# A change to a kernel

A Trainium2 kernel in raw Bass. Each change is traced through the code before it is run; then its result is given, and at the end why.

## The inputs

From the reference program:

~~~python
kernel_name = 'mk_metaformer_d2_conv_nchw384_1a81e6'
~~~

The reference program's inputs, by name, type and shape:

~~~text
x: float32 [4, 384, 32, 32]
L0_conv_x_proj_weight: float32 [4, 44, 384]
L0_conv_dt_projs_weight: float32 [4, 384, 12]
L0_conv_dt_projs_bias: float32 [4, 384]
L0_conv_A_logs: float32 [1536, 16]
L0_conv_Ds: float32 [1536]
L0_conv_ln_weight: float32 [384]
L0_conv_ln_bias: float32 [384]
L0_ffn_c_fc_1: float32 [1536, 32]
L0_ffn_c_fc_2: float32 [1, 12]
L0_ffn_c_proj_1: float32 [32, 1536]
L0_ffn_c_proj_2: float32 [12, 1]
L1_conv_in_proj_w: float32 [1536, 384]
L1_conv_conv_w: float32 [768, 4]
L1_conv_conv_b: float32 [768]
L1_conv_x_proj_w: float32 [56, 768]
L1_conv_dt_proj_w: float32 [768, 24]
L1_conv_dt_proj_b: float32 [768]
L1_conv_A_log: float32 [768, 16]
L1_conv_D: float32 [768]
L1_conv_out_proj_w: float32 [384, 768]
L1_conv_ln_gamma: float32 [384]
L1_conv_ln_beta: float32 [384]
L1_ffn_gate_w: float32 [384, 4]
L1_ffn_gate_b: float32 [4]
L1_ffn_w1: float32 [4, 384, 1536]
L1_ffn_b1: float32 [4, 1536]
L1_ffn_w2: float32 [4, 1536, 384]
L1_ffn_b2: float32 [4, 384]
~~~

## The kernel

This version passes the check below. Parts that the changes do not touch are left out, as marked.

~~~python
from contextlib import ExitStack
import numpy as np
import concourse.bass as bass
import concourse.mybir as mybir
ALU = mybir.AluOpType
ACT = mybir.ActivationFunctionType
AX = mybir.AxisListType
F32 = mybir.dt.float32
F32R = mybir.dt.float32r
BF16 = mybir.dt.bfloat16
EXP_LN = "natural_log_exp_and_others"
P = 128
B, C, HH, WW = 4, 384, 32, 32
L = HH * WW
CT = C // P
HALF = 512
NH = L // HALF
# ... lines 18 to 24 left out
FF, RANK = 1536, 32
FT = FF // P
KR = C // RANK
E, HID = 4, 1536
HT = HID // P
SLICE = 3
SLICES = HT // SLICE
TT = L // P
VEC = {}
# ... lines 34 to 37 left out
    VEC[_name] = (_at, _at + _n)
    _at += _n
VEC_N = _at
def cols(c):
    return slice(c * HALF, (c + 1) * HALF)
# ... lines 43 to 51 left out
class Program:
    def __init__(self, nc, io):
        self.nc, self.io = nc, io
        self.last = None
    def clear_last(self, eng, stage):
        if self.last is not None:
            for s in self.last.all:
                eng.sem_clear(s)
        self.last = stage
def load_weights(p, m, st):
    nc, io = p.nc, p.io
    with nc.Block() as block:
        @block.sync
        def _(eng):
# ... lines 66 to 75 left out
            eng.dma_start(m.lowk[96:97 + R0, 0:K0 * C], io["dtw0"]).then_inc(st.big, 16)
            eng.dma_start(m.lowk[96:97 + R1, K0 * C:K0 * C + DI], io["dtw1"]).then_inc(st.big, 16)
            eng.dma_start(m.fc2[:, :, :], io["proj1"]).then_inc(st.kron, 16)
            eng.dma_start(m.w1x[:, :, :], io["w1x"]).then_inc(st.big, 16)
            eng.wait_ge(st.big, 16 * 4)
            p.clear_last(eng, st)
        @block.vector
        def _(eng):
            eng.memset(m.eps5[:, :], 1e-5).then_inc(st.own, 1)
            eng.memset(m.eps6[:, :], 1e-6).then_inc(st.own, 1)
            eng.wait_ge(st.small, 16 * 7)
            for kt in range(CT):
                a = VEC["c2"][0] + kt
                eng.tensor_scalar(m.kin[:, kt, :], m.kmask[:, kt, :], m.vec[:, a:a + 1], None,
                                  ALU.mult).then_inc(st.own, 1)
            eng.tensor_tensor(m.kout[0:2 * RANK, :], m.emask[0:2 * RANK, :], m.c2p[0:2 * RANK, :],
                              ALU.mult).then_inc(st.own, 1)
            eng.wait_ge(st.kron, 16)
            eng.tensor_copy(m.proj1[:, :, 0:RANK], m.fc2[:, :, :]).then_inc(st.split, 1)
            eng.wait_ge(st.split, 1)
            eng.tensor_tensor(m.proj1[:, :, RANK:2 * RANK], m.fc2[:, :, :], m.proj1[:, :, 0:RANK].bitcast(F32),
                              ALU.subtract).then_inc(st.own, 1)
            eng.wait_ge(st.exped, 2)
            eng.tensor_scalar(m.A0[:, :], m.A0[:, :], -1.0, None, ALU.mult).then_inc(st.own, 1)
            eng.tensor_scalar(m.A1[:, :], m.A1[:, :], -1.0, None, ALU.mult).then_inc(st.own, 1)
            d = m.vec[:, VEC["D0"][0]:VEC["D0"][1]].rearrange("p (k t) -> p t k", t=CT)
            eng.tensor_reduce(m.Dsum[:, :], d, AX.X, ALU.add).then_inc(st.own, 1)
        @block.scalar
        def _(eng):
# ... lines 105 to 111 stand in the diff
        def _(eng):
            p.clear_last(eng, st)
# ... lines 114 to 119 stand in the diff
                if load is not None:
                    eng.wait_ge((st.loaded0, st.loaded1)[c], 16)
                for k in range(CT):
                    mm = eng.matmul(ps[:, c, :], m.mean_mat[:, :], src[:, k, cols(c)], start=k == 0, stop=k == CT - 1)
                mm.then_inc(st.mean, 1)
            for c in range(NH):
                eng.wait_ge(st.squared, c + 1)
                for k in range(CT):
                    mm = eng.matmul(ps[:, 2 + c, :], m.mean_mat[:, :], sq[:, k, cols(c)], start=k == 0, stop=k == CT - 1)
                mm.then_inc(st.variance, 1)
        @block.vector
        def _(eng):
            for c in range(NH):
                eng.wait_ge(st.mean, c + 1)
                eng.tensor_tensor(dst[:, :, cols(c)], src[:, :, cols(c)], over_tiles(ps[:, c, :]),
                                  ALU.subtract).then_inc(st.centred, 1)
            for c in range(NH):
                eng.wait_ge(st.rstd, c + 1)
                eng.wait_ge(st.centred, c + 1)
                eng.tensor_tensor(dst[:, :, cols(c)], dst[:, :, cols(c)], over_tiles(rstd[:, cols(c)]),
                                  ALU.mult).then_inc(st.normed, 1)
        @block.scalar
        def _(eng):
            eng.preload_act_table_set(EXP_LN)
            for c in range(NH):
                eng.wait_ge(st.centred, c + 1)
                eng.activation(sq[:, :, cols(c)], dst[:, :, cols(c)], ACT.Square).then_inc(st.squared, 1)
            for c in range(NH):
                eng.wait_ge(st.variance, c + 1)
                eng.activation(rstd[:, cols(c)], ps[:, 2 + c, :], ACT.Ln, bias=eps[:, :]).then_inc(st.logged, 1)
                eng.wait_ge(st.logged, c + 1)
                eng.activation(rstd[:, cols(c)], rstd[:, cols(c)], ACT.Exp, scale=-0.5).then_inc(st.rstd, 1)
def selective_scans(p, m, st, phases, load_ahead=None, turned=None):
    nc, ps, low = p.nc, m.ps, m.low
# ... lines 154 to 172 left out
    def row(ph, n):
# ... lines 174 to 176 left out
    with nc.Block() as block:
        @block.sync
        def _(eng):
            p.clear_last(eng, st)
            if load_ahead is not None:
                eng.wait_ge(st.scanned, SCAN0 + STEPS)
                load_ahead(eng, st.loaded)
                eng.wait_ge(st.loaded, 16)
        @block.tensor
        def _(eng):
            eng.sem_inc(st.summed, SUM0)
            def project(ph, c):
# ... lines 189 to 191 left out
                for k, src in enumerate(x.kts):
                    mm = eng.matmul(ps[0:96 + x.rank, c, :], x.wx(k), src[:, cols(c)],
                                    start=k == 0, stop=k == len(x.kts) - 1)
                mm.then_inc(st.projected, 1)
            def dt_product(ph, j):
# ... lines 197 to 199 left out
                for c in range(NH):
                    mm = eng.matmul(ps[:, bank + c, :], m.lowk[96:97 + x.rank, a:a + P],
                                    low[96:97 + x.rank, cols(c)], start=True, stop=True)
                mm.then_inc(st.dt, 1)
            def broadcast(ph, q, i, r):
# ... lines 205 to 207 left out
                for c in range(NH):
                    mm = eng.matmul(ps[:, c, :], lhs.to_broadcast([96, P]), parts(ph)[0:96, cols(c)],
# ... lines 210 to 217 left out
            def add(ph, q, i, j, first=False, last=False):
# ... lines 219 to 223 left out
                for c in range(NH):
                    mm = eng.matmul(ps[:, 2 * j + 2 + c, :], m.ident[:, :], m.prod[:, j, cols(c)],
# ... lines 226 to 233 left out
            def turn_out(ph, n):
                q, i = n // 2, n % 2
                ahead = row(ph, n + 2)
# ... lines 237 to 276 left out
        def _(eng):
# ... lines 278 to 291 left out
            def evacuate(ph, q, i, r):
                ring, used, first = ((m.Bb, st.dbu, DBU0), (m.Cb, st.prod, PROD0))[r]
# ... lines 294 to 327 left out
            def ahead(ph, at):
# ... lines 329 to 419 left out
        def _(eng):
# ... lines 421 to 431 left out
            def delta(ph, j):
                slot = ph % 2
# ... lines 434 to 444 left out
            def weigh(ph, q, s):
                j = s % CT
                if j == 0:
                    eng.wait_ge(st.evacuated, q * 4 + (ph * 2 * N + 2 * (s // CT) + 2 + EVAC0))
                eng.wait_ge(st.scanned, q * 6 + (ph * STEPS + s + 1 + SCAN0))
                eng.wait_ge(st.summed, q * 6 + (ph * STEPS + s + 1))
                eng.tensor_tensor(m.prod[:, j, :], m.h[:, j, :], m.Cb[:, s // CT, :], ALU.mult).then_inc(st.prod, 1)
# ... lines 452 to 501 left out
        def _(eng):
            p.clear_last(eng, st)
        @block.scalar
        def _(eng):
            for k in range(CT):
                w, b = VEC["ln_w"][0] + k, VEC["ln_b"][0] + k
                eng.activation(y[:, k, :], y[:, k, :], ACT.Gelu, bias=m.vec[:, b:b + 1],
                               scale=m.vec[:, w:w + 1]).then_inc(st.gelu, 1)
        @block.vector
        def _(eng):
            for k in range(CT):
                eng.wait_ge(st.gelu, k + 1)
                eng.tensor_tensor(m.x[:, k, :], m.x[:, k, :], y[:, k, :], ALU.add).then_inc(st.added, 1)
def kron_ffn(p, m, st, u, w_in):
    nc, ps = p.nc, m.ps
    SLOTS = 4
    HRING = 4
    hid = m.prod[:, 0:2, :].rearrange("p a (b n) -> p (a b) n", n=HALF)
    z, g, h_hi, h_lo, w_up = m.kron_z, m.Bb[:, 1, :], m.kron_h_hi, m.kron_h_lo, m.kron_up
    raw = m.big[:, 0:2, :].rearrange("p a n -> p (a n)")[0:3 * RANK, 0:FF]
    with nc.Block() as block:
        @block.sync
        def _(eng):
            p.clear_last(eng, st)
            eng.dma_start(raw, p.io["fc1"]).then_inc(st.raw, 16)
            eng.dma_start(w_in, p.io["w_in"]).then_inc(st.loaded, 16)
            eng.wait_ge(st.loaded, 16)
        @block.tensor
        def _(eng):
            for c in range(NH):
                for k in range(CT):
                    mm = eng.matmul(ps[0:3 * RANK, c, :], m.kin[:, k, :], u[:, k, cols(c)], start=k == 0, stop=k == CT - 1)
                mm.then_inc(st.narrow, 1)
            def up(s):
                c, f = s // FT, s % FT
                if s == 0:
                    eng.wait_ge(st.w_up, 2)
                if f == 0:
                    eng.wait_ge(st.z, 2 * (c + 1))
                if s >= SLOTS:
                    eng.wait_ge(st.gelu, s - SLOTS + 1)
                eng.matmul(ps[:, 2 + s % SLOTS, :], w_up[0:3 * RANK, f * P:(f + 1) * P],
                           z[0:3 * RANK, cols(c)], start=True, stop=True).then_inc(st.up, 1)
            def down(s):
                c, f = s // FT, s % FT
                eng.wait_ge(st.split, s + 1)
                eng.matmul(ps[0:2 * RANK, 6 + c, :], m.proj1[:, f, :], h_hi[:, s % HRING, :], start=f == 0, stop=False,
                           skip_group_check=True)
                eng.matmul(ps[0:2 * RANK, 6 + c, :], m.proj1[:, f, :], h_lo[:, s % HRING, :], start=False,
                           stop=f == FT - 1, skip_group_check=True).then_inc(st.down, 1)
            def widen(c):
                eng.wait_ge(st.g, c + 1)
                for k in range(CT):
                    s = c * CT + k
                    if s >= 2:
                        eng.wait_ge(st.added, s - 1)
                    eng.matmul(ps[:, s % 2, :], m.kout[0:2 * RANK, k * P:(k + 1) * P], g[0:2 * RANK, cols(c)],
                               start=True, stop=True).then_inc(st.wide, 1)
            up(0)
            up(1)
            for s in range(NH * FT):
                if s + 2 < NH * FT:
                    up(s + 2)
                down(s)
            for c in range(NH):
                widen(c)
        @block.scalar
        def _(eng):
            for s in range(NH * FT):
# ... lines 571 to 577 stand in the diff
            eng.tensor_copy(w_up[0:3 * RANK, :], raw).then_inc(st.w_up, 1)
            eng.wait_ge(st.w_up, 1)
            eng.tensor_tensor(w_up[2 * RANK:3 * RANK, :], raw[2 * RANK:3 * RANK, :],
                              w_up[2 * RANK:3 * RANK, :].bitcast(F32), ALU.subtract).then_inc(st.w_up, 1)
            for c in range(NH):
                eng.wait_ge(st.narrow, c + 1)
                eng.tensor_copy(z[0:3 * RANK, cols(c)], ps[0:3 * RANK, c, :]).then_inc(st.z, 1)
                eng.wait_ge(st.z, 2 * c + 1)
                eng.tensor_tensor(z[RANK:2 * RANK, cols(c)], ps[RANK:2 * RANK, c, :],
# ... lines 587 to 596 stand in the diff
                eng.wait_ge(st.down, (c + 1) * FT)
                eng.tensor_copy(g[0:2 * RANK, cols(c)], ps[0:2 * RANK, 6 + c, :]).then_inc(st.g, 1)
            for c in range(NH):
                for k in range(CT):
                    s = c * CT + k
                    eng.wait_ge(st.wide, s + 1)
                    eng.tensor_tensor(m.x[:, k, cols(c)], m.x[:, k, cols(c)], ps[:, s % 2, :], ALU.add).then_inc(st.added, 1)
def in_projection(p, m, st, w_in, u, xin, z):
    nc, ps = p.nc, m.ps
    SETS = 4
    acc = m.dBu
    with nc.Block() as block:
        @block.sync
        def _(eng):
            p.clear_last(eng, st)
        @block.tensor
        def _(eng):
            for f in range(2 * DT1):
                if f >= SETS:
                    t = (f - SETS) // 2
                    eng.wait_ge(st.silu_z if f % 2 else st.tap, t + 1 if f % 2 else TAPS * (t + 1))
                w = (f // 2) * P + (DI if f % 2 else 0)
                for c in range(NH):
                    for k in range(CT):
                        mm = eng.matmul(ps[:, 2 * (f % SETS) + c, :], w_in[:, k, w:w + P], u[:, k, cols(c)],
                                        start=k == 0, stop=k == CT - 1)
                mm.then_inc(st.product, 1)
# ... lines 624 to 641 left out
        def _(eng):
            for t in range(DT1):
                f = 2 * t + 1
                eng.wait_ge(st.product, f + 1)
                eng.activation(z[:, t, :].rearrange("p (c n) -> p c n", c=NH), ps[:, 2 * (f % SETS):2 * (f % SETS) + 2, :],
                               ACT.Silu).then_inc(st.silu_z, 1)
                eng.wait_ge(st.tap, TAPS * (t + 1))
                eng.activation(xin[:, t, :], acc[:, t % 3, :], ACT.Silu).then_inc(st.silu_x, 1)
def out_projection(p, m, st, w_out, y, z, out):
    nc, ps = p.nc, m.ps
    with nc.Block() as block:
        @block.sync
        def _(eng):
            p.clear_last(eng, st)
        @block.tensor
        def _(eng):
            for f in range(CT):
                for c in range(NH):
                    for k in range(DT1):
                        if f == 0 and c == 0:
                            eng.wait_ge(st.gated, k + 1)
                        mm = eng.matmul(ps[:, 2 * f + c, :], w_out[:, k, f * P:(f + 1) * P], z[:, k, cols(c)],
                                        start=k == 0, stop=k == DT1 - 1)
                mm.then_inc(st.product, 1)
        @block.vector
        def _(eng):
            for t in range(DT1):
                eng.tensor_tensor(z[:, t, :], z[:, t, :], y[:, t, :], ALU.mult).then_inc(st.gated, 1)
        @block.scalar
        def _(eng):
            for f in range(CT):
                eng.wait_ge(st.product, f + 1)
                eng.activation(out[:, f, :].rearrange("p (c n) -> p c n", c=NH), ps[:, 2 * f:2 * f + 2, :],
                               ACT.Copy).then_inc(st.copied, 1)
def affine_residual(p, m, st, y):
    with p.nc.Block() as block:
        @block.sync
        def _(eng):
            p.clear_last(eng, st)
        @block.vector
        def _(eng):
            for k in range(CT):
                g, b = VEC["gamma"][0] + k, VEC["beta"][0] + k
                eng.tensor_scalar(y[:, k, :], y[:, k, :], m.vec[:, g:g + 1], m.vec[:, b:b + 1], ALU.mult,
                                  ALU.add).then_inc(st.scaled, 1)
# ... lines 687 to 758 stand in the diff
        return eng.matmul(out_ap, w_lo, x_hi, start=False, stop=stop, skip_group_check=True)
    with nc.Block() as block:
# ... lines 761 to 789 stand in the diff
                e, s, u = i // SLICES, i % SLICES, i * UNITS + v
                t = s * SLICE + v // NH
                b = VEC["b1"][0] + e * HT + t
                eng.wait_ge(st.hidden, u + 1)
                if u >= RING:
                    eng.wait_ge(st.h_split, u - RING + 1)
                eng.activation(g.hid[:, u % RING, :], ps[:, 6 + u % 2, :], ACT.Gelu,
                               bias=m.vec[:, b:b + 1]).then_inc(st.gelu, 1)
            def high(i):
                slot = i % 2
                eng.wait_ge(st.got[slot], 32 * (i // 2 + 1))
                for raw, hi in ((g.raw1, g.w1_hi), (g.raw2, g.w2_hi)):
                    if i >= 2:
# ... lines 803 to 863 stand in the diff
                mm.then_inc(st.rows, 1)
            def up(i, v):
                slot, u = i % 2, i * UNITS + v
# ... lines 867 to 876 stand in the diff
                                g.u_hi[:, k, cols(c)], g.u_lo[:, k, cols(c)], k == 0, k == CT - 1)
                mm.then_inc(st.hidden, 1)
            def down(i, v):
                e, s, slot, u = i // SLICES, i % SLICES, i % 2, i * UNITS + v
                t, c = v // NH, v % NH
                if e and s == 0 and v < NH:
                    eng.wait_ge(st.weighed, (e - 1) * CT * NH + (v + 1) * CT)
                eng.wait_ge(st.h_split, u + 1)
                for f in range(CT):
                    w = slice(f * P, (f + 1) * P)
                    mm = passes(eng, ps[:, 2 * f + c, :], g.w2_hi[:, slot, t, w], g.w2_lo[:, slot, t, w],
# ... lines 888 to 903 stand in the diff
        banks = ctx.enter_context(nc.psum_tensor("banks", [P, 8, HALF], F32))
        resident = tensors(nc, ctx, [
                ("x", [P, CT, L], F32), ("vec", [P, VEC_N], F32), ("ident", [P, P], F32), ("mean_mat", [P, P], F32),
                ("pick", [P, BC], BF16), ("eps5", [P, 1], F32), ("eps6", [P, 1], F32), ("Dsum", [P, CT], F32),
                ("kin", [P, CT, 3 * RANK], F32), ("kout", [P, C], F32), ("A0", [P, K0 * N * CT], F32),
                ("A1", [P, N * DT1], F32), ("w0x", [P, K0, CT, 96 + R0], F32), ("lowk", [P, K0 * C + DI], F32),
                ("proj1", [P, FT, 2 * RANK], F32R), ("w1x", [P, DT1, 96 + R1], F32)])
        def stage(name, *signals):
            return semaphores(nc, ctx, name, *signals)
        s_load = stage("load", "small", "alog", "kron", "big", "split", "own", "exped")
        ln = ("loaded0", "loaded1", "mean", "centred", "squared", "variance", "logged", "rstd", "normed")
        s_norm = [stage("norm_a", *ln), stage("norm_b", *ln)]
        s_scan = stage("scan", "projected", "ones", "first", "low", "left", "second", "third", "parts", "dt", "capped",
# ... lines 917 to 928 stand in the diff
            m = Named(ps=banks, **resident, **tensors(nc, once, [
                ("kmask", [P, CT, 3 * RANK], F32), ("emask", [P, C], F32), ("c2p", [P, C], F32),
                    ("fc2", [P, FT, RANK], F32)]))
            load_weights(p, m, s_load)
        with nc.Block() as block:
            @block.sync
            def _(eng):
                p.clear_last(eng, None)
        p.last = s_moe
        with nc.Fori(0, B) as b:
            x_in = io["x"][b]
            with ExitStack() as conv:
                m = Named(ps=banks, **resident, **tensors(nc, conv, [
# ... lines 942 to 945 left out
                def scan_tensors(stack, layer):
                    made = tensors(nc, stack, [
                        (f"dA{layer}", [P, CT, L], F32), (f"dBu{layer}", [P, CT, L], F32),
                        (f"parts{layer}", [P, 2, L], BF16), (f"low{layer}", [P, L], F32)])
                    return Named(m, **{name[:-1]: t for name, t in made.items()})
                rstd = m.Cb[:, 0, :]
# ... lines 952 to 964 left out
                def direction(k, take):
                    src = ut if k % 2 else u
                    return Named(project=True, kts=[src[:, t, :] for t in range(CT)], wx=lambda t: m.w0x[:, k, t, :],
                                 rank=R0, dt_at=k * C, u=lambda j: src[:, j, :],
# ... lines 969 to 986 left out
                def group(t0):
                    def take_group(eng, j, y):
                        t, d = t0 + j, VEC["D1"][0] + t0 + j
                        eng.scalar_tensor_tensor(out=xin[:, t, :], in0=xin[:, t, :], scalar=m.vec[:, d:d + 1], in1=y,
                                                 op0=ALU.mult, op1=ALU.add).then_inc(s_scan.taken, 1)
                    return Named(project=t0 == 0, kts=[xin[:, t, :] for t in range(DT1)], wx=lambda t: m.w1x[:, t, :],
                                 rank=R1, dt_at=K0 * C + t0 * P, u=lambda j: xin[:, t0 + j, :],
                                 A=m.A1, a_at=t0 * N, reverse=False, take=take_group, after=False)
                selective_scans(p, ms, s_scan, [group(CT * i) for i in range(GROUPS1)],
                                load_ahead=lambda eng, done: eng.dma_start(w_out, p.io["w_out"]).then_inc(done, 16))
                out_projection(p, m, s_out, w_out, xin, z, m.h)
                layer_norm(p, m, s_norm[0], m.h, m.h, m.prod, rstd, m.eps5)
                affine_residual(p, m, s_aff, m.h)
            with ExitStack() as moe:
                SL = SLICE * P
                m = Named(ps=banks, **resident)
                g = Named(**tensors(nc, moe, [
                        ("un", [P, CT, L], F32),
                        ("u_hi", [P, CT, L], F32R), ("u_lo", [P, CT, L], F32R),
                        ("raw1", [P, 2, CT, SL], F32), ("raw2", [P, 2, SLICE, C], F32),
                        ("w1_hi", [P, 2, CT, SL], F32R), ("w1_lo", [P, 2, CT, SL], F32R),
                        ("w2_hi", [P, 2, SLICE, C], F32R), ("w2_lo", [P, 2, SLICE, C], F32R),
                        ("hid", [P, 3, HALF], F32), ("h_hi", [P, 3, HALF], F32R), ("h_lo", [P, 3, HALF], F32R),
# ... lines 1010 to 1024 stand in the diff
            def _(eng):
                p.clear_last(eng, None)
def kernel(**inputs):
    import concourse.bacc as bacc
    import ml_dtypes
    from concourse.bass_utils import run_bass_kernel_spmd
    a = {k: np.asarray(v) for k, v in inputs.items()}
    def rows(v, t):
        return v.reshape(t, P, *v.shape[1:]).swapaxes(0, 1)
    wx0 = a["L0_conv_x_proj_weight"]
    bc = wx0[:, R0:]
    wx0 = np.concatenate([bc, bc, bc, wx0[:, :R0]], axis=1).transpose(2, 0, 1)
# ... lines 1037 to 1039 left out
    vec = {
        "D0": a["L0_conv_Ds"].reshape(K0 * CT, P).T,
        "D1": a["L1_conv_D"].reshape(DT1, P).T,
        "conv_w": rows(a["L1_conv_conv_w"], DT1).reshape(P, -1), "conv_b": a["L1_conv_conv_b"].reshape(DT1, P).T,
# ... lines 1044 to 1050 left out
    block = np.arange(C)[:, None] // KR == np.arange(RANK)[None]
    arrays = {
# ... lines 1053 to 1057 left out
        "kmask": rows(np.tile(block.astype(np.float32), (1, 3)), CT),
# ... lines 1059 to 1075 left out
    io = {n[:-3]: nc.dram_tensor(n, v.shape, mybir.dt.from_np(v.dtype), kind="ExternalInput").ap()
# ... lines 1077 to 1082 left out
~~~

## The check

Each version is built for the chip and then run in the instruction-level simulator with its race detector on. The run must end, and the outputs must be finite and agree with the reference within bounds. A version can fail by a data race, a semaphore race, a deadlock, NaN or inf, wrong values, a read of memory that it has not written, or a refusal by the build. The simulator fills memory that was never written with NaN and refuses most reads of bytes that still belong to an earlier tile. The race detector takes semaphore waits and drains, with what follows from them, as order. Queue order serves between TensorE's matmuls and transposes, except in the row-tile case below; on another engine it does not order a compute instruction's write after an earlier compute instruction's read, whatever the distance. It also counts as data races, when nothing orders them, two engines on one PSUM bank and 32-partition quadrant, reads included; two matmuls from different row tiles of one tiling mode into one bank and quadrant; and two Pool instructions in which different Q7 cores both read or both write the same 16 partitions, the cores being counted from each operand's start partition. A wait on an engine's compute instruction covers its earlier compute instructions. Most reads of SBUF or PSUM bytes last written under another tensor's name are refused, padding included.

## Change 1, to the kernel above

~~~diff
--- before.py
+++ after.py
@@ -105,7 +105,7 @@
             eng.wait_ge(st.alog, 32)
             eng.activation(m.A0[:, :], m.A0[:, :], ACT.Exp).then_inc(st.exped, 1)
             eng.activation(m.A1[:, :], m.A1[:, :], ACT.Exp).then_inc(st.exped, 1)
-def layer_norm(p, m, st, src, dst, sq, rstd, eps, load=None):
+def layer_norm(p, m, st, src, dst, sq, rstd, eps, load=None, fetch=None, aside=None):
     nc, ps = p.nc, m.ps
     with nc.Block() as block:
         @block.sync
@@ -114,6 +114,12 @@
             if load is not None:
                 for c in range(NH):
                     eng.dma_start(src[:, :, cols(c)], load[:, :, cols(c)]).then_inc((st.loaded0, st.loaded1)[c], 16)
+            if fetch is not None:
+                fetch(eng)
+        @block.gpsimd
+        def _(eng):
+            if aside is not None:
+                aside(eng)
         @block.tensor
         def _(eng):
             for c in range(NH):
@@ -571,7 +577,10 @@
                 eng.wait_ge(st.up, s + 1)
                 if s >= HRING:
                     eng.wait_ge(st.split, s - HRING + 1)
-                eng.activation(hid[:, s % HRING, :], ps[:, 2 + s % SLOTS, :], ACT.Gelu).then_inc(st.gelu, 1)
+                eng.activation(hid[:, s % HRING, :], ps[:, 2 + s % SLOTS, :], ACT.Gelu).then_inc(st.whole, 1)
+                if s >= HRING:
+                    eng.wait_ge(st.down, s - HRING + 1)
+                eng.activation(h_hi[:, s % HRING, :], ps[:, 2 + s % SLOTS, :], ACT.Gelu).then_inc(st.gelu, 1)
         @block.vector
         def _(eng):
             eng.wait_ge(st.raw, 16)
@@ -587,10 +596,9 @@
                                   z[RANK:2 * RANK, cols(c)].bitcast(F32), ALU.subtract).then_inc(st.z, 1)
             for s in range(NH * FT):
                 eng.wait_ge(st.gelu, s + 1)
+                eng.wait_ge(st.whole, s + 1)
                 if s >= HRING:
                     eng.wait_ge(st.down, s - HRING + 1)
-                eng.tensor_copy(h_hi[:, s % HRING, :], hid[:, s % HRING, :]).then_inc(st.high, 1)
-                eng.wait_ge(st.high, s + 1)
                 eng.tensor_tensor(h_lo[:, s % HRING, :], hid[:, s % HRING, :], h_hi[:, s % HRING, :].bitcast(F32),
                                   ALU.subtract).then_inc(st.split, 1)
             for c in range(NH):
@@ -687,72 +695,39 @@
             for k in range(CT):
                 eng.wait_ge(st.scaled, k + 1)
                 eng.tensor_tensor(m.x[:, k, :], m.x[:, k, :], y[:, k, :], ALU.add).then_inc(st.added, 1)
-def gates(p, m, g, st, u):
+def expert_slice(p, g, st, eng, i):
+    e, s, slot = i // SLICES, i % SLICES, i % 2
+    w = SLICE * P
+    eng.dma_start(g.raw1[:, slot, :, :], p.io["w1"][:, e, :, s * w:(s + 1) * w]).then_inc(st.got[slot], 16)
+    eng.dma_start(g.raw2[:, slot, :, :], p.io["w2"][:, e, s * SLICE:(s + 1) * SLICE, :]).then_inc(st.got[slot], 16)
+def low_weights(g, st, eng, i):
+    slot = i % 2
+    eng.wait_ge(st.high, 2 * i + 2)
+    eng.wait_ge(st.got[slot], 32 * (i // 2 + 1))
+    for raw, hi, lo in ((g.raw1, g.w1_hi, g.w1_lo), (g.raw2, g.w2_hi, g.w2_lo)):
+        if i >= 2:
+            eng.wait_ge(st.down, (i - 1) * SLICE * NH)
+        eng.tensor_tensor(lo[:, slot, :, :], raw[:, slot, :, :], hi[:, slot, :, :].bitcast(F32),
+                          ALU.subtract).then_inc(st.split, 1)
+def first_slice(g, st, eng):
+    eng.memset(g.ones[:, :], 1.0).then_inc(st.ones, 1)
+    eng.wait_ge(st.ones, 1)
+    eng.wait_ge(st.got[0], 32)
+    eng.tensor_copy(g.w1_hi[:, 0, :, :], g.raw1[:, 0, :, :]).then_inc(st.high, 1)
+    eng.wait_ge(st.high, 1)
+    eng.tensor_copy(g.w2_hi[:, 0, :, :], g.raw2[:, 0, :, :]).then_inc(st.high, 1)
+    low_weights(g, st, eng, 0)
+def experts(p, m, g, st, out):
     nc, ps = p.nc, m.ps
+    UNITS = SLICE * NH
+    ALL = E * SLICES * UNITS
+    RING = 3
+    FIRST_ROW = 12
+    ROWS = E * NH
+    LEAD = 1
     gw = m.vec[:, VEC["gate_w"][0]:VEC["gate_w"][1]].rearrange("p (k e) -> p k e", e=E)
     gb = m.vec[:, VEC["gate_b"][0]:VEC["gate_b"][1]]
     pr, rank, t1, t2 = g.probs, g.rank, g.t1, g.t2
-    with nc.Block() as block:
-        @block.sync
-        def _(eng):
-            p.clear_last(eng, st)
-        @block.tensor
-        def _(eng):
-            for t in range(TT):
-                for k in range(CT):
-                    mm = eng.matmul(ps[:, 0, t * E:(t + 1) * E], u[:, k, t * P:(t + 1) * P], gw[:, k, :],
-                                    start=k == 0, stop=k == CT - 1)
-            mm.then_inc(st.scores, 1)
-        @block.scalar
-        def _(eng):
-            for k in range(CT):
-                eng.activation(g.u_hi[:, k, :], u[:, k, :], ACT.Copy).then_inc(st.high, 1)
-            eng.wait_ge(st.step, 3)
-            eng.activation(pr[:, :, :], pr[:, :, :], ACT.Exp).then_inc(st.exped, 1)
-        @block.gpsimd
-        def _(eng):
-            for k in range(CT):
-                eng.wait_ge(st.high, k + 1)
-                eng.tensor_tensor(g.u_lo[:, k, :], u[:, k, :], g.u_hi[:, k, :].bitcast(F32), ALU.subtract).then_inc(st.low, 1)
-        @block.vector
-        def _(eng):
-            n = [0]
-            def then(ins):
-                n[0] += 1
-                ins.then_inc(st.step, 1)
-                eng.wait_ge(st.step, n[0])
-            def each(ap):
-                return ap.unsqueeze(2).to_broadcast([P, TT, E])
-            eng.wait_ge(st.scores, 1)
-            then(eng.tensor_tensor(pr[:, :, :], ps[:, 0, 0:TT * E].rearrange("p (t e) -> p t e", e=E),
-                                   gb.unsqueeze(1).to_broadcast([P, TT, E]), ALU.add))
-            then(eng.tensor_reduce(t1[:, :], pr[:, :, :], AX.X, ALU.max))
-            then(eng.tensor_tensor(pr[:, :, :], pr[:, :, :], each(t1[:, :]), ALU.subtract))
-            eng.wait_ge(st.exped, 1)
-            then(eng.tensor_reduce(t1[:, :], pr[:, :, :], AX.X, ALU.add))
-            then(eng.reciprocal(t2[:, :], t1[:, :]))
-            then(eng.tensor_tensor(pr[:, :, :], pr[:, :, :], each(t2[:, :]), ALU.mult))
-            for e in range(E):
-                first = True
-                for o in range(E):
-                    if o == e:
-                        continue
-                    dst = rank[:, :, e] if first else t1[:, :]
-                    then(eng.tensor_tensor(dst, pr[:, :, o], pr[:, :, e], ALU.is_ge if o < e else ALU.is_gt))
-                    if not first:
-                        then(eng.tensor_tensor(rank[:, :, e], rank[:, :, e], t1[:, :], ALU.add))
-                    first = False
-            then(eng.tensor_scalar(rank[:, :, :], rank[:, :, :], 2.0, None, ALU.is_lt))
-            then(eng.tensor_tensor(pr[:, :, :], pr[:, :, :], rank[:, :, :], ALU.mult))
-            then(eng.tensor_reduce(t1[:, :], pr[:, :, :], AX.X, ALU.add))
-            then(eng.tensor_scalar(t1[:, :], t1[:, :], 1e-9, None, ALU.add))
-            then(eng.reciprocal(t2[:, :], t1[:, :]))
-            then(eng.tensor_tensor(g.comb[:, :, :], pr[:, :, :], each(t2[:, :]), ALU.mult))
-def experts(p, m, g, st, out):
-    nc, ps, io = p.nc, m.ps, p.io
-    SL = SLICE * P
-    UNITS = SLICE * NH
-    RING = 3
     def passes(eng, out_ap, w_hi, w_lo, x_hi, x_lo, start, stop):
         eng.matmul(out_ap, w_hi, x_hi, start=start, stop=False, skip_group_check=True)
         eng.matmul(out_ap, w_hi, x_lo, start=False, stop=False, skip_group_check=True)
@@ -761,29 +736,17 @@
         @block.sync
         def _(eng):
             p.clear_last(eng, st)
-            def fetch(e, s, slot):
-                eng.dma_start(g.raw1[:, slot, :, :], io["w1"][:, e, :, s * SL:(s + 1) * SL]).then_inc(st.got[slot], 16)
-                eng.dma_start(g.raw2[:, slot, :, :], io["w2"][:, e, s * SLICE:(s + 1) * SLICE, :]).then_inc(st.got[slot], 16)
-            for e in range(E):
-                for s in range(SLICES):
-                    i = e * SLICES + s
-                    if i >= 2:
-                        eng.wait_ge(st.split, 2 * (i - 1))
-                    fetch(e, s, i % 2)
-            eng.wait_ge(st.added, E * CT * NH)
-            eng.dma_start(out, m.x[:, :, :]).then_inc(st.stored, 16)
-            eng.wait_ge(st.stored, 16)
+            for i in range(2, E * SLICES):
+                eng.wait_ge(st.split, 2 * (i - 1))
+                expert_slice(p, g, st, eng, i)
+            for c in range(NH):
+                eng.wait_ge(st.added, (E - 1) * CT * NH + (c + 1) * CT)
+                eng.dma_start(out[:, :, cols(c)], m.x[:, :, cols(c)]).then_inc(st.stored, 16)
+            eng.wait_ge(st.stored, 16 * NH)
         @block.gpsimd
         def _(eng):
-            for i in range(E * SLICES):
-                slot = i % 2
-                eng.wait_ge(st.high, 2 * i + 2)
-                eng.wait_ge(st.got[slot], 32 * (i // 2 + 1))
-                for raw, hi, lo in ((g.raw1, g.w1_hi, g.w1_lo), (g.raw2, g.w2_hi, g.w2_lo)):
-                    if i >= 2:
-                        eng.wait_ge(st.down, (i - 1) * UNITS)
-                    eng.tensor_tensor(lo[:, slot, :, :], raw[:, slot, :, :], hi[:, slot, :, :].bitcast(F32),
-                                      ALU.subtract).then_inc(st.split, 1)
+            for i in range(1, E * SLICES):
+                low_weights(g, st, eng, i)
         @block.scalar
         def _(eng):
             def gelu(i, v):
@@ -803,61 +766,125 @@
                         eng.wait_ge(st.down, (i - 1) * UNITS)
                         eng.wait_ge(st.split, 2 * (i - 1))
                     eng.activation(hi[:, slot, :, :], raw[:, slot, :, :], ACT.Copy).then_inc(st.high, 1)
-            high(0)
-            high(1)
+            for c in range(NH):
+                eng.activation(g.u_hi[:, :, cols(c)], g.un[:, :, cols(c)], ACT.Copy).then_inc(st.u_high, 1)
             for i in range(E * SLICES):
                 for v in range(UNITS):
                     gelu(i, v)
-                    if v == 1 and 1 <= i < E * SLICES - 1:
+                    if i == 0 and v == 1:
+                        eng.wait_ge(st.step, 3)
+                        eng.activation(pr[:, :, :], pr[:, :, :], ACT.Exp).then_inc(st.exped, 1)
+                    if v == 1 and i < E * SLICES - 1:
                         high(i + 1)
         @block.vector
         def _(eng):
-            def comb_rows(e, c):
+            n = [0]
+            def then(ins):
+                n[0] += 1
+                ins.then_inc(st.step, 1)
+                eng.wait_ge(st.step, n[0])
+            def each(ap):
+                return ap.unsqueeze(2).to_broadcast([P, TT, E])
+            def shift_scores():
+                eng.wait_ge(st.scores, 1)
+                then(eng.tensor_tensor(pr[:, :, :], ps[:, 6, 0:TT * E].rearrange("p (t e) -> p t e", e=E),
+                                       gb.unsqueeze(1).to_broadcast([P, TT, E]), ALU.add))
+                then(eng.tensor_reduce(t1[:, :], pr[:, :, :], AX.X, ALU.max))
+                then(eng.tensor_tensor(pr[:, :, :], pr[:, :, :], each(t1[:, :]), ALU.subtract))
+            def norm_probs():
+                eng.wait_ge(st.exped, 1)
+                then(eng.tensor_reduce(t1[:, :], pr[:, :, :], AX.X, ALU.add))
+                then(eng.reciprocal(t2[:, :], t1[:, :]))
+                then(eng.tensor_tensor(pr[:, :, :], pr[:, :, :], each(t2[:, :]), ALU.mult))
+            def rank_expert(e):
+                first = True
+                for o in range(E):
+                    if o == e:
+                        continue
+                    dst = rank[:, :, e] if first else t1[:, :]
+                    then(eng.tensor_tensor(dst, pr[:, :, o], pr[:, :, e], ALU.is_ge if o < e else ALU.is_gt))
+                    if not first:
+                        then(eng.tensor_tensor(rank[:, :, e], rank[:, :, e], t1[:, :], ALU.add))
+                    first = False
+            def keep_two():
+                then(eng.tensor_scalar(rank[:, :, :], rank[:, :, :], 2.0, None, ALU.is_lt))
+                then(eng.tensor_tensor(pr[:, :, :], pr[:, :, :], rank[:, :, :], ALU.mult))
+                then(eng.tensor_reduce(t1[:, :], pr[:, :, :], AX.X, ALU.add))
+                then(eng.tensor_scalar(t1[:, :], t1[:, :], 1e-9, None, ALU.add))
+                then(eng.reciprocal(t2[:, :], t1[:, :]))
+                then(eng.tensor_tensor(g.comb[:, :, :], pr[:, :, :], each(t2[:, :]), ALU.mult))
+            def comb_diagonal(r):
+                e, c = r // NH, r % NH
+                if e:
+                    eng.wait_ge(st.rows, r - NH + 1)
                 for t in range(HALF // P):
                     tile = c * (HALF // P) + t
                     eng.tensor_scalar(g.diag[:, tile, :], m.ident[:, :], g.comb[:, tile, e:e + 1], None,
                                       ALU.mult).then_inc(st.diag, 1)
-            for e in range(E):
-                for c in range(NH):
+            def take_row(r):
+                e, c = r // NH, r % NH
+                eng.wait_ge(st.rows, r + 1)
+                eng.tensor_copy(g.row[:, e, cols(c)], ps[:, 6 + c, :]).then_inc(st.row_taken, 1)
+            def split_unit(u):
+                eng.wait_ge(st.gelu, u + 1)
+                if u >= RING:
+                    eng.wait_ge(st.down, u - RING + 1)
+                eng.tensor_copy(g.h_hi[:, u % RING, :], g.hid[:, u % RING, :]).then_inc(st.h_high, 1)
+                eng.wait_ge(st.h_high, u + 1)
+                eng.tensor_tensor(g.h_lo[:, u % RING, :], g.hid[:, u % RING, :],
+                                  g.h_hi[:, u % RING, :].bitcast(F32), ALU.subtract).then_inc(st.h_split, 1)
+            def weigh(e, c):
+                eng.wait_ge(st.down, (e + 1) * SLICES * UNITS - (NH - 1 - c))
+                for f in range(CT):
+                    b = VEC["b2"][0] + e * CT + f
                     if e:
-                        eng.wait_ge(st.rows, (e - 1) * NH + c + 1)
-                    comb_rows(e, c)
-                for c in range(NH):
-                    eng.wait_ge(st.rows, e * NH + c + 1)
-                    eng.tensor_copy(g.row[:, e, cols(c)], ps[:, 6 + c, :]).then_inc(st.row_taken, 1)
+                        eng.wait_ge(st.added, (e - 1) * CT * NH + c * CT + f + 1)
+                    eng.wait_ge(st.row_taken, ROWS)
+                    eng.scalar_tensor_tensor(out=g.tmp[:, c * CT + f, :], in0=ps[:, 2 * f + c, :],
+                                             scalar=m.vec[:, b:b + 1], in1=g.row[:, e, cols(c)], op0=ALU.add,
+                                             op1=ALU.mult).then_inc(st.weighed, 1)
+            def accumulate(e, c):
+                for f in range(CT):
+                    s = e * CT * NH + c * CT + f
+                    eng.wait_ge(st.weighed, s + 1)
+                    if e:
+                        eng.wait_ge(st.added, s - CT * NH + 1)
+                    eng.tensor_tensor(m.x[:, f, cols(c)], m.x[:, f, cols(c)], g.tmp[:, c * CT + f, :],
+                                      ALU.add).then_inc(st.added, 1)
+            for c in range(NH):
+                eng.wait_ge(st.u_high, c + 1)
+                eng.tensor_tensor(g.u_lo[:, :, cols(c)], g.un[:, :, cols(c)], g.u_hi[:, :, cols(c)].bitcast(F32),
+                                  ALU.subtract).then_inc(st.u_split, 1)
+                if c == 0:
+                    shift_scores()
             for e in range(E):
                 for u in range(e * SLICES * UNITS, (e + 1) * SLICES * UNITS):
-                    eng.wait_ge(st.gelu, u + 1)
-                    if u >= RING:
-                        eng.wait_ge(st.down, u - RING + 1)
-                    eng.tensor_copy(g.h_hi[:, u % RING, :], g.hid[:, u % RING, :]).then_inc(st.h_high, 1)
-                    eng.wait_ge(st.h_high, u + 1)
-                    eng.tensor_tensor(g.h_lo[:, u % RING, :], g.hid[:, u % RING, :],
-                                      g.h_hi[:, u % RING, :].bitcast(F32), ALU.subtract).then_inc(st.h_split, 1)
-                for c in range(NH):
-                    eng.wait_ge(st.down, (e + 1) * SLICES * UNITS - (NH - 1 - c))
-                    for f in range(CT):
-                        b = VEC["b2"][0] + e * CT + f
-                        if e:
-                            eng.wait_ge(st.added, (e - 1) * CT * NH + c * CT + f + 1)
-                        eng.wait_ge(st.row_taken, E * NH)
-                        eng.scalar_tensor_tensor(out=g.tmp[:, c * CT + f, :], in0=ps[:, 2 * f + c, :],
-                                                 scalar=m.vec[:, b:b + 1], in1=g.row[:, e, cols(c)], op0=ALU.add,
-                                                 op1=ALU.mult).then_inc(st.weighed, 1)
-                for c in range(NH):
-                    for f in range(CT):
-                        s = e * CT * NH + c * CT + f
-                        eng.wait_ge(st.weighed, s + 1)
-                        if e:
-                            eng.wait_ge(st.added, s - CT * NH + 1)
-                        eng.tensor_tensor(m.x[:, f, cols(c)], m.x[:, f, cols(c)], g.tmp[:, c * CT + f, :],
-                                          ALU.add).then_inc(st.added, 1)
+                    split_unit(u)
+                    if u == 3:
+                        norm_probs()
+                    if 4 <= u < 4 + E:
+                        rank_expert(u - 4)
+                    if u == 8:
+                        keep_two()
+                    if 0 <= u - FIRST_ROW - 1 < ROWS:
+                        take_row(u - FIRST_ROW - 1)
+                    if 0 <= u - FIRST_ROW + LEAD < ROWS:
+                        comb_diagonal(u - FIRST_ROW + LEAD)
+                if e < E - 1:
+                    for c in range(NH):
+                        weigh(e, c)
+                    for c in range(NH):
+                        accumulate(e, c)
+                else:
+                    for c in range(NH):
+                        weigh(e, c)
+                        accumulate(e, c)
         @block.tensor
         def _(eng):
-            def rows(e, c):
-                if e:
-                    eng.wait_ge(st.row_taken, (e - 1) * NH + c + 1)
-                eng.wait_ge(st.diag, (e * NH + c + 1) * (HALF // P))
+            def row_product(r):
+                c = r % NH
+                eng.wait_ge(st.diag, (r + 1) * (HALF // P))
+                eng.wait_ge(st.gelu, FIRST_ROW + r + 1)
                 for t in range(HALF // P):
                     mm = eng.matmul(ps[:, 6 + c, t * P:(t + 1) * P], g.ones[:, :], g.diag[:, c * (HALF // P) + t, :],
                                     start=True, stop=True)
@@ -867,10 +894,14 @@
                 t, c = v // NH, v % NH
                 if v == 0:
                     eng.wait_ge(st.split, 2 * (i + 1))
-                if u < 2:
-                    eng.wait_ge(st.row_taken, (E - 1) * NH + u + 1)
+                if u < NH:
+                    eng.wait_ge(st.u_split, c + 1)
+                if u == 0:
+                    eng.wait_ge(st.step, 1)
                 if u >= 2:
                     eng.wait_ge(st.gelu, u - 1)
+                if 0 <= u - 2 - FIRST_ROW < ROWS:
+                    eng.wait_ge(st.row_taken, u - 2 - FIRST_ROW + 1)
                 for k in range(CT):
                     w = slice(t * P, (t + 1) * P)
                     mm = passes(eng, ps[:, 6 + u % 2, :], g.w1_hi[:, slot, k, w], g.w1_lo[:, slot, k, w],
@@ -888,16 +919,24 @@
                                 g.h_hi[:, u % RING, :], g.h_lo[:, u % RING, :], s == 0 and t == 0,
                                 s == SLICES - 1 and t == SLICE - 1)
                 mm.then_inc(st.down, 1)
-            for e in range(E):
-                for c in range(NH):
-                    rows(e, c)
-            units = [(i, v) for i in range(E * SLICES) for v in range(UNITS)]
-            up(*units[0])
-            up(*units[1])
-            for n, (i, v) in enumerate(units):
-                if n + 2 < len(units):
-                    up(*units[n + 2])
-                down(i, v)
+            for t in range(TT):
+                for k in range(CT):
+                    mm = eng.matmul(ps[:, 6, t * E:(t + 1) * E], g.un[:, k, t * P:(t + 1) * P], gw[:, k, :],
+                                    start=k == 0, stop=k == CT - 1)
+            mm.then_inc(st.scores, 1)
+            up(0, 0)
+            up(0, 1)
+            for u in range(ALL):
+                r = u - FIRST_ROW
+                ahead = divmod(u + 2, UNITS) if u + 2 < ALL else None
+                if 0 <= r < ROWS:
+                    row_product(r)
+                    down(*divmod(u, UNITS))
+                    up(*ahead)
+                else:
+                    if ahead:
+                        up(*ahead)
+                    down(*divmod(u, UNITS))
 def build(nc, io, out):
     with ExitStack() as ctx:
         p = Program(nc, io)
@@ -917,12 +956,11 @@
                        "got_dt", "exped", "logged", "loaded", "turned", "delta", "du", "evacuated", "broadcast", "decay", "dbu", "scanned", "prod", "summed",
                        "taken")
         s_gelu = stage("gelu", "gelu", "added")
-        s_ffn = stage("ffn", "loaded", "raw", "w_up", "narrow", "z", "up", "gelu", "high", "split", "down", "g", "wide", "added")
+        s_ffn = stage("ffn", "loaded", "raw", "w_up", "narrow", "z", "up", "whole", "gelu", "split", "down", "g", "wide", "added")
         s_xz = stage("xz", "product", "tap", "silu_z", "silu_x")
         s_out = stage("out", "gated", "product", "copied")
         s_aff = stage("affine", "scaled", "added")
-        s_gate = stage("gate", "scores", "high", "low", "step", "exped")
-        s_moe = stage("moe", "got0", "got1", "high", "split", "hidden", "gelu", "h_high", "h_split", "down",
+        s_moe = stage("moe", "ones", "got0", "got1", "scores", "step", "exped", "u_high", "u_split", "high", "split", "hidden", "gelu", "h_high", "h_split", "down",
                       "diag", "rows", "row_taken", "weighed", "added", "stored")
         s_moe.got = [s_moe.got0, s_moe.got1]
         with ExitStack() as once:
@@ -1010,15 +1048,9 @@
                         ("row", [P, E, L], F32), ("tmp", [P, CT * NH, HALF], F32), ("diag", [P, TT, P], F32),
                         ("ones", [P, P], F32), ("probs", [P, TT, E], F32), ("rank", [P, TT, E], F32),
                         ("comb", [P, TT, E], F32), ("t1", [P, TT], F32), ("t2", [P, TT], F32)]))
-                layer_norm(p, m, s_norm[1], m.x, g.un, g.tmp[:, :, :].rearrange("p (k c) n -> p k (c n)", c=NH), g.row[:, 0, :], m.eps5)
-                with nc.Block() as block:
-                    @block.sync
-                    def _(eng):
-                        p.clear_last(eng, None)
-                    @block.vector
-                    def _(eng):
-                        eng.memset(g.ones[:, :], 1.0)
-                gates(p, m, g, s_gate, g.un)
+                layer_norm(p, m, s_norm[1], m.x, g.un, g.tmp[:, :, :].rearrange("p (k c) n -> p k (c n)", c=NH), g.row[:, 0, :], m.eps5,
+                           fetch=lambda eng: [expert_slice(p, g, s_moe, eng, i) for i in range(2)],
+                           aside=lambda eng: first_slice(g, s_moe, eng))
                 experts(p, m, g, s_moe, out[b])
         with nc.Block() as block:
             @block.sync
~~~

### Trace

1. Hunks in order.
- `layer_norm` gains `fetch` (sync queue) and `aside` (Pool).
- `kron_ffn` scalar: Gelu runs twice from PSUM banks 2..5, to `hid` (`st.whole`) and to `h_hi` (`st.gelu`).
- `kron_ffn` vector: the copy and `st.high` go, and a wait on `st.whole` comes.
- `gates` goes. `expert_slice`, `low_weights`, `first_slice` and the constants of `experts` come.
- Sync and Pool of `experts` start at slices 2 and 1; the store is split in two.
- Scalar: `u_high`, Exp after unit 1, `high(i + 1)` from i = 0.
- Vector: gate arithmetic, diagonals and row copies go between units.
- Tensor: scores in bank 6, row products at units 12..19, new waits in `up`.
- Stages: `s_gate` removed, `s_moe` and `s_ffn` lists changed; the call passes the lambdas.

2. Do the early increments of `s_moe` meet a clear? `p.last = s_moe` precedes the loop, so the first stage of an iteration clears `s_moe`. `layer_norm` with `s_norm[1]` clears `s_aff`, and `experts` then clears `s_norm[1]`. No clear of `s_moe` lies between `fetch` and its consumers. The next iteration's first stage, or the final `clear_last(eng, None)`, clears it after the block of `experts`. The removed middle block had cleared `s_norm[1]`; `experts` now does. Closed.

3. Fetch and first slice. Slots 0 and 1 each get two DMAs, so got0 = got1 = 32. Pool waits `st.got[0]` at 32, the full count of both. The Trainium skill's DMA page warns that an intermediate count proves nothing; 32 is everything issued on got0 so far. Slot 1 may still be landing when the block ends, but `high(1)` waits got1 at 32 and so does `low_weights(1)`. The next increment of got0 (slice 2) waits split 2, after Pool has passed its wait; slice 3 waits split 4, after `low_weights(1)`, which itself follows `high(1)`. Buffers `raw1`, `w1_hi` and so on are distinct from `g.tmp`, `g.row` and `g.un`, which the norm uses.

4. Pool operands. All are SBUF, which Pool may access. `tensor_copy` F32 to F32R is elementwise; `low_weights` waits high 2 before reading the copies, and every instruction spans partitions 0..127, so each core keeps its own 16. `split` reaches 2. In `experts`, `high(1)` brings high to 4, `low_weights(1)` waits 4. `high` has Pool increments in one block and scalar increments in the next, with no wait straddling them ambiguously. `g.ones` is written by the memset before the block ends, and read by row products later.

5. `kron_ffn`, s = 0: up 1, hid[0], whole 1, h_hi[0], gelu 1; vector subtracts, split 1. s = 4: `hid` waits split 1 (the vector has read both slots 0), then `h_hi` waits down 1 (the tensor reads of h_hi[0] are done). Does the scalar wait on down deadlock? At tensor trip s, `up(s + 2)` needs gelu s−1, and `down(s)` needs split s+1, which needs gelu(s), which needs down(s−4). All are earlier. s = 23: down 20, split 20; satisfied. The bank is reused only after `st.gelu`, the second read, so both PSUM reads precede the overwrite. The vector waits both signals. Closed.

6. Start of `experts`. Scores go to bank 6. Can `up(0, 0)` overwrite them? It waits step 1, which is the vector's only read of the scores. Vector: u_high 1, u_lo first half, scores 1, three steps, u_high 2, u_lo second half. Tensor: split 2, u_split 1, step 1 for unit 0; u_split 2 for unit 1. `u_lo`'s writer has waited on `u_high`, so u_split also covers `u_hi`. Scalar then does gelu 0 and 1, waits step 3, and runs Exp. Vector meets exped at u = 3; scalar got there after unit 1, with no wait on unit 3. No cycle. `pr` is untouched by vector between step 3 and exped. Each dependent gate operation has its `then` wait; the total is 3+3+20+6 = 32 steps.

7. Gate schedule. SLICES = 4, UNITS = 6, 24 units an expert, ALL = 96. Ranks run at u = 4..7, `keep_two` at 8, diagonal r at u = 11 + r (11..18), row copy r at u = 13 + r (13..20). All lie in expert 0, so row_taken 8 exists before `weigh(0, 0)`. `comb` is complete, with its wait, before u = 11.

8. Row products in banks 6 and 7. At tensor trip 12 + r, ups through 13 + r are issued. Bank 6 + r%2 last held unit 12 + r; `row_product` waits gelu 13 + r, so that unit has been read. Next in the bank is `up(14 + r)`, which waits row_taken r + 1. The scalar reads of unit 13 + r are in the other bank. So no two engines share a bank unordered. Diagonal r ≥ 2 waits rows r − 1, the product r − 2 that read the same four tiles; r = 2: rows 1, tiles 0..3.

9. Deadlock there? Trip 12: row 0 needs diag 4 (vector u = 11, needing gelu 12, down 9) and gelu 13. Then `down(12)` needs h_split 13. Then `up(14)` needs row_taken 1, which vector reaches after split_unit(13): gelu 14, from `up(13)` issued at trip 11, and down 11. The order down-then-up suffices. Meanwhile scalar after gelu 13 runs `high(3)`: down 12, already issued through trip 11, and split 4.
Trip 16: `up(18)` starts slice 3 and waits split 8; Pool `low_weights(3)` needs high 8, from `high(3)` after unit 13, and down 12. Satisfied.
Trip 19: row 7 needs diag 32 (u = 18) and gelu 20; `up(21)` needs row_taken 8 at vector u = 20, gelu 21 from `up(20)` issued at trip 18. Trip 20 returns to the normal order; `up(22)` waits gelu 21. `high(4)` after unit 19 needs down 18 and split 6, both from earlier trips. No cycle.

10. First weights: slot reuse. `high(2)` at i = 1, v = 1 waits down 6 and split 2; fetch i = 2 waits split 2, after slot 0's raw was read by both copies and subtractions. Last: `high(15)` at i = 14; the guard `i < E * SLICES - 1` stops there. Consistent with Pool's range 1..15.

11. Tail. Expert 3: weigh c = 0 gives weighed 21, accumulate gives added 21; then c = 1 gives 24. The store of half 0 waits 18 + 3 = 21, half 1 waits 24; the halves are disjoint, so the store of half 0 does not meet the accumulation of half 1. The final wait is for both DMAs, 32. `weigh` c = 0 waits down 95, whose last unit 94 is the final one in the even banks; unit 95 writes odd banks.

12. Space: the moe tensor list shown does not grow, and semaphores rise by one net. ScalarE table switching between Gelu and Exp was needed across blocks already; the Trainium skill's ScalarE page says the compiler's back end places a load before an activation needing one.

13. Weighing: no fault was met. The riskiest new access is the row product in bank 6 + c between two hidden units, closed by `eng.wait_ge(st.gelu, FIRST_ROW + r + 1)` before it and `eng.wait_ge(st.row_taken, u - 2 - FIRST_ROW + 1)` after it. The residual risk is the prefetch crossing the block boundary, closed by the got waits. The forecast is that the version passes.

Verdict before the run: it passes the check (chance of passing: 88 in 100).

### Result

The version passed the check.

## Why change 1 passed

A near version deadlocked:

~~~text
DeadlockException: Deadlock detected!
simulate(): machine quiescent with 27 timeline(s) still parked — deadlock:
  core 0 I-7347: parked on SemWait { wait: SyncWait { sync_type: semaphore, id: 183, ant_name: Some("moe_split"), wait_mode: sem_ge_imm, wait_value: Some(10), wait_reg: None }, receive_overhead_ns: 0 }
  core 0 I-7409: parked on SemWait { wait: SyncWait { sync_type: semaphore, id: 182, ant_name: Some("moe_high"), wait_mode: sem_ge_imm, wait_value: Some(10), wait_reg: None }, receive_overhead_ns: 8 }
[cut]
~~~

From that version to this one:

~~~diff
--- before.py
+++ after.py
@@ -725,5 +725,5 @@
     FIRST_ROW = 12
     ROWS = E * NH
-    LEAD = 3
+    LEAD = 1
     gw = m.vec[:, VEC["gate_w"][0]:VEC["gate_w"][1]].rearrange("p (k e) -> p k e", e=E)
     gb = m.vec[:, VEC["gate_b"][0]:VEC["gate_b"][1]]
~~~

The tightest place is the loop of waits between diagonals, row products and row copies. `comb_diagonal(r)` runs at unit 11 + r with `LEAD = 1`, and for r ≥ 2 it waits rows r − 1, that is `row_product(r - 2)` at tensor trip 10 + r. For r ≥ 3 the trip before that one ends in `up(11 + r)`, which waits row_taken r − 2. Vector gives that at unit 10 + r, one unit before the diagonal, so `LEAD = 1` keeps the order sound.

With `LEAD = 3` the diagonal moves to unit 9 + r. At unit 12, `comb_diagonal(3)` waits rows 2, from `row_product(1)` at trip 13. Trip 12 must first finish `up(14)`, which waits row_taken 1, and `take_row(0)` comes only at vector unit 13. Vector and tensor wait on each other.

The printed waits fit as consequences: `high(3)` follows unit 13, leaving high and split at 8. High 10 is the Pool wait of `low_weights` for slice 4, since `high(4)` follows unit 19. Split 10 is likely the sync wait before slice 6. The vector and tensor waits are not in the part printed. The rule comes from the code: an in-order stream cannot reach an increment that stands behind its own wait.

On a chip. No chip run of this version is shown, and a pass in the simulator leaves that open.

The trace in hindsight. The forecast was right. Steps 8 and 9 decided it: step 9 followed `up(14)` to row_taken 1 and to vector unit 13. But step 8 took the diagonal's wait on rows only as protection of its four tiles, and step 9 never put that wait into the cycle test, although it is the wait that deadlocked the near version. Its "No cycle" is true, with that closing reason missing. The riskiest access named in step 13, the bank shared with hidden units, is a different risk from the one the near version met. The pass settles, in the simulator, the prefetch across the block boundary that step 13 left as residual.

To carry over. When work is interleaved into two engines' in-order loops at fixed offsets, check every wait at its new offset, reuse waits included, against the trip of the other engine that satisfies it and against what that trip must wait for first.
